# Extra TensorE matmuls ahead of the window sums in the second layer's aggregation

A Trainium2 kernel in raw Bass, reviewed for correctness before it was run.

## The reference

~~~python
import numpy as np
import jax
import jax.numpy as jnp
def _softmax(x, axis=-1):
    return jax.nn.softmax(x, axis=axis)
def _gelu(x):
    return jax.nn.gelu(x, approximate=True)
def _silu(x):
    return jax.nn.silu(x)
def _sigmoid(x):
    return jax.nn.sigmoid(x)
def _layernorm(x, axis=-1, eps=1e-05):
    m = jnp.mean(x, axis=axis, keepdims=True)
    v = jnp.var(x, axis=axis, keepdims=True)
    return (x - m) / jnp.sqrt(v + eps)
def _scatter_add(tgt, idx, src, axis=0):
    return tgt.at[idx].add(src)
def _segment_sum(src, seg, n):
    return jax.ops.segment_sum(src, seg, n)
kernel_name = 'mk_gnn_resnorm_d4_gnn_r16_048ff0'
def setup_inputs(seed: int=0):
    np.random.seed(seed)
    _w = jnp.asarray
    def _rec_inputs():
        import jax
        import jax.numpy as jnp
        _gk = jax.random.key(seed)
        x = -0.0002117 + 1 * jax.random.normal(jax.random.fold_in(_gk, 1), (6250, 256), jnp.float32)
        _s = jax.random.randint(jax.random.fold_in(_gk, 2), (50000,), 0, 6250, jnp.int32)
        _d = jax.random.randint(jax.random.fold_in(_gk, 3), (50000,), 0, 6250, jnp.int32)
        _loop = jnp.arange(6250, dtype=jnp.int32)
        src = jnp.concatenate([_s, _d, _loop])
        dst = jnp.concatenate([_d, _s, _loop])
        _o = jnp.argsort(dst, stable=True)
        src = src[_o]
        dst = dst[_o]
        edge_weight = jax.random.uniform(jax.random.fold_in(_gk, 14), (106250,), jnp.float32, 0.0, 1)
        edge_weight1 = jax.random.uniform(jax.random.fold_in(_gk, 15), (106250, 1), jnp.float32, 0.0, 1)
        return (x, src, dst, edge_weight, edge_weight1)
    x, src, dst, edge_weight, edge_weight1 = _rec_inputs()
    def _L0_gnn_setup():
        import jax, jax.numpy as jnp
        import numpy as np
        BN_EPS = 1e-05
        IDX = np.array([[0, 1, 2, 3, 4, 5, 6, 7], [1, 0, 3, 2, 5, 4, 7, 6], [2, 3, 0, 1, 6, 7, 4, 5], [3, 2, 1, 0, 7, 6, 5, 4], [4, 5, 6, 7, 0, 1, 2, 3], [5, 4, 7, 6, 1, 0, 3, 2], [6, 7, 4, 5, 2, 3, 0, 1], [7, 6, 5, 4, 3, 2, 1, 0]], dtype=np.int32)
        SIGN = np.array([[1, 1, 1, 1, 1, 1, 1, 1], [1, -1, 1, -1, 1, -1, -1, 1], [1, -1, -1, 1, 1, 1, -1, -1], [1, 1, -1, -1, 1, -1, 1, -1], [1, -1, -1, -1, -1, 1, 1, 1], [1, 1, -1, 1, -1, -1, -1, 1], [1, 1, 1, -1, -1, 1, -1, -1], [1, -1, 1, 1, -1, -1, 1, -1]], dtype=np.float32)
        def make_octonion_mul(kernel):
            in8, out = kernel.shape
            out8 = out // 8
            a = kernel.reshape(in8, 8, out8).transpose(1, 0, 2)
            blocks = jnp.asarray(SIGN)[:, :, None, None] * a[jnp.asarray(IDX)]
            return jnp.transpose(blocks, (1, 2, 0, 3)).reshape(8 * in8, out)
        key = jax.random.key(seed)
        ks = jax.random.split(key, 5)
        N, E, D_IN, D_OUT = (6250, 200000, 256, 256)
        stdv = float(np.sqrt(6.0 / (D_IN // 8 + D_OUT)))
        return {'x': jax.random.normal(ks[0], (N, D_IN), dtype=jnp.float32), 'weight': jax.random.uniform(ks[1], (D_IN // 8, D_OUT), dtype=jnp.float32, minval=-stdv, maxval=stdv), 'gamma': jnp.ones((D_OUT,), dtype=jnp.float32), 'beta': jnp.zeros((D_OUT,), dtype=jnp.float32), 'edge_weight': jax.random.uniform(ks[2], (E,), dtype=jnp.float32), 'edge_src': jax.random.randint(ks[3], (E,), 0, N, dtype=jnp.int32), 'edge_dst': jax.random.randint(ks[4], (E,), 0, N, dtype=jnp.int32)}
    _L0_gnn_all = _L0_gnn_setup()
    _L0_gnn_in = {k: v for k, v in _L0_gnn_all.items() if k in ('weight', 'gamma', 'beta')}
    del _L0_gnn_all
    def _L1_gnn_setup():
        import jax, jax.numpy as jnp
        import numpy as np
        BS = 512
        EMBED = 256
        NHEAD = 8
        HDIM = EMBED // NHEAD
        E = BS * BS
        def _xavier(key, shape):
            lim = float(np.sqrt(6.0 / (shape[0] + shape[1])))
            return jax.random.uniform(key, shape, jnp.float32, -lim, lim)
        key = jax.random.key(seed)
        ks = jax.random.split(key, 6)
        feats = jax.random.normal(ks[0], (BS, EMBED), jnp.float32)
        dst = jnp.repeat(jnp.arange(BS), BS)
        src = jnp.tile(jnp.arange(BS), BS)
        edge_index = jnp.stack([src, dst], axis=1).astype(jnp.int32)
        edge_attr = jnp.zeros((E, 1), jnp.float32)
        return {'feats': feats, 'edge_index': edge_index, 'edge_attr': edge_attr, 'Wq': _xavier(ks[1], (EMBED, EMBED)), 'bq': jnp.zeros((EMBED,), jnp.float32), 'Wk': _xavier(ks[2], (EMBED, EMBED)), 'bk': jnp.zeros((EMBED,), jnp.float32), 'Wv': _xavier(ks[3], (EMBED, EMBED)), 'bv': jnp.zeros((EMBED,), jnp.float32), 'Wo': _xavier(ks[4], (EMBED, EMBED)), 'bo': jnp.zeros((EMBED,), jnp.float32)}
    _L1_gnn_all = _L1_gnn_setup()
    _L1_gnn_in = {k: v for k, v in _L1_gnn_all.items() if k in ('Wq', 'bq', 'Wk', 'bk', 'Wv', 'bv', 'Wo', 'bo')}
    del _L1_gnn_all
    def _L2_gnn_setup():
        import jax, jax.numpy as jnp
        import numpy as np
        N = 1250
        E = 20000
        D_IN = 256
        HID = 64
        HEADS = 4
        D_OUT = 256
        EPS = 1e-05
        SLOPE = 0.2
        def _gat(x, src, dst, W, a_src, a_dst, b, heads, ch, concat):
            n = x.shape[0]
            h = (x @ W).reshape(n, heads, ch)
            es = (h * a_src).sum(-1)
            ed = (h * a_dst).sum(-1)
            e = jax.nn.leaky_relu(es[src] + ed[dst], SLOPE)
            m = jax.ops.segment_max(e, dst, num_segments=n)
            w = jnp.exp(e - m[dst])
            den = jax.ops.segment_sum(w, dst, num_segments=n)
            alpha = w / den[dst]
            msg = h[src] * alpha[:, :, None]
            out = jax.ops.segment_sum(msg, dst, num_segments=n)
            out = out.reshape(n, heads * ch) if concat else out.mean(axis=1)
            return out + b
        def _layernorm(x, g, b):
            mu = x.mean(-1, keepdims=True)
            v = ((x - mu) ** 2).mean(-1, keepdims=True)
            return (x - mu) * jax.lax.rsqrt(v + EPS) * g + b
        key = jax.random.key(seed)
        ks = jax.random.split(key, 10)
        def glorot(k, shape):
            fan_in, fan_out = (shape[0], int(np.prod(shape[1:])))
            s = np.sqrt(2.0 / (fan_in + fan_out)).astype(np.float32)
            return jax.random.normal(k, shape, dtype=jnp.float32) * s
        x = jax.random.normal(ks[0], (N, D_IN), dtype=jnp.float32)
        edge_index = jax.random.randint(ks[1], (2, E), 0, N, dtype=jnp.int64)
        return {'x': x, 'edge_index': edge_index, 'W1': glorot(ks[2], (D_IN, HEADS * HID)), 'a1_src': glorot(ks[3], (HEADS, HID)), 'a1_dst': glorot(ks[4], (HEADS, HID)), 'b1': jnp.zeros((HEADS * HID,), jnp.float32), 'ln_g': jnp.ones((HEADS * HID,), jnp.float32), 'ln_b': jnp.zeros((HEADS * HID,), jnp.float32), 'W2': glorot(ks[5], (HEADS * HID, D_OUT)), 'a2_src': glorot(ks[6], (1, D_OUT)), 'a2_dst': glorot(ks[7], (1, D_OUT)), 'b2': jnp.zeros((D_OUT,), jnp.float32)}
    _L2_gnn_all = _L2_gnn_setup()
    _L2_gnn_in = {k: v for k, v in _L2_gnn_all.items() if k in ('W1', 'a1_src', 'a1_dst', 'b1', 'ln_g', 'ln_b', 'W2', 'a2_src', 'a2_dst', 'b2')}
    del _L2_gnn_all
    def _L3_gnn_setup():
        import jax, jax.numpy as jnp
        import numpy as np
        N_NODES = 6250
        N_EDGES = 18750
        D = 256
        BN_EPS = 1e-05
        key = jax.random.key(seed)
        k1, k2, k3, k4 = jax.random.split(key, 4)
        x = jax.random.normal(k1, (N_NODES, D), dtype=jnp.float32)
        edge_index = jax.random.randint(k2, (2, N_EDGES), 0, N_NODES, dtype=jnp.int64)
        W = jax.random.normal(k3, (D, D), dtype=jnp.float32) / np.sqrt(D)
        b = jax.random.normal(k4, (D,), dtype=jnp.float32) * 0.01
        gamma = jnp.ones((D,), dtype=jnp.float32)
        beta = jnp.zeros((D,), dtype=jnp.float32)
        return {'x': x, 'edge_index': edge_index, 'W': W, 'b': b, 'gamma': gamma, 'beta': beta}
    _L3_gnn_all = _L3_gnn_setup()
    _L3_gnn_in = {k: v for k, v in _L3_gnn_all.items() if k in ('W', 'b', 'gamma', 'beta')}
    del _L3_gnn_all
    return {'x': x, 'src': src, 'dst': dst, 'edge_weight': edge_weight, 'edge_weight1': edge_weight1, 'L0_gnn_weight': _L0_gnn_in['weight'], 'L0_gnn_gamma': _L0_gnn_in['gamma'], 'L0_gnn_beta': _L0_gnn_in['beta'], 'L1_gnn_Wq': _L1_gnn_in['Wq'], 'L1_gnn_bq': _L1_gnn_in['bq'], 'L1_gnn_Wk': _L1_gnn_in['Wk'], 'L1_gnn_bk': _L1_gnn_in['bk'], 'L1_gnn_Wv': _L1_gnn_in['Wv'], 'L1_gnn_bv': _L1_gnn_in['bv'], 'L1_gnn_Wo': _L1_gnn_in['Wo'], 'L1_gnn_bo': _L1_gnn_in['bo'], 'L2_gnn_W1': _L2_gnn_in['W1'], 'L2_gnn_a1_src': _L2_gnn_in['a1_src'], 'L2_gnn_a1_dst': _L2_gnn_in['a1_dst'], 'L2_gnn_b1': _L2_gnn_in['b1'], 'L2_gnn_ln_g': _L2_gnn_in['ln_g'], 'L2_gnn_ln_b': _L2_gnn_in['ln_b'], 'L2_gnn_W2': _L2_gnn_in['W2'], 'L2_gnn_a2_src': _L2_gnn_in['a2_src'], 'L2_gnn_a2_dst': _L2_gnn_in['a2_dst'], 'L2_gnn_b2': _L2_gnn_in['b2'], 'L3_gnn_W': _L3_gnn_in['W'], 'L3_gnn_b': _L3_gnn_in['b'], 'L3_gnn_gamma': _L3_gnn_in['gamma'], 'L3_gnn_beta': _L3_gnn_in['beta']}
def reference(x, src, dst, edge_weight, edge_weight1, L0_gnn_weight, L0_gnn_gamma, L0_gnn_beta, L1_gnn_Wq, L1_gnn_bq, L1_gnn_Wk, L1_gnn_bk, L1_gnn_Wv, L1_gnn_bv, L1_gnn_Wo, L1_gnn_bo, L2_gnn_W1, L2_gnn_a1_src, L2_gnn_a1_dst, L2_gnn_b1, L2_gnn_ln_g, L2_gnn_ln_b, L2_gnn_W2, L2_gnn_a2_src, L2_gnn_a2_dst, L2_gnn_b2, L3_gnn_W, L3_gnn_b, L3_gnn_gamma, L3_gnn_beta):
    import jax
    import jax.numpy as jnp
    def _L0_gnn_ref(x, weight, gamma, beta, edge_weight, edge_src, edge_dst):
        import jax, jax.numpy as jnp
        import numpy as np
        BN_EPS = 1e-05
        IDX = np.array([[0, 1, 2, 3, 4, 5, 6, 7], [1, 0, 3, 2, 5, 4, 7, 6], [2, 3, 0, 1, 6, 7, 4, 5], [3, 2, 1, 0, 7, 6, 5, 4], [4, 5, 6, 7, 0, 1, 2, 3], [5, 4, 7, 6, 1, 0, 3, 2], [6, 7, 4, 5, 2, 3, 0, 1], [7, 6, 5, 4, 3, 2, 1, 0]], dtype=np.int32)
        SIGN = np.array([[1, 1, 1, 1, 1, 1, 1, 1], [1, -1, 1, -1, 1, -1, -1, 1], [1, -1, -1, 1, 1, 1, -1, -1], [1, 1, -1, -1, 1, -1, 1, -1], [1, -1, -1, -1, -1, 1, 1, 1], [1, 1, -1, 1, -1, -1, -1, 1], [1, 1, 1, -1, -1, 1, -1, -1], [1, -1, 1, 1, -1, -1, 1, -1]], dtype=np.float32)
        def make_octonion_mul(kernel):
            in8, out = kernel.shape
            out8 = out // 8
            a = kernel.reshape(in8, 8, out8).transpose(1, 0, 2)
            blocks = jnp.asarray(SIGN)[:, :, None, None] * a[jnp.asarray(IDX)]
            return jnp.transpose(blocks, (1, 2, 0, 3)).reshape(8 * in8, out)
        N = x.shape[0]
        hamilton = make_octonion_mul(weight)
        support = x @ hamilton
        msgs = edge_weight[:, None] * support[edge_src]
        out = jax.ops.segment_sum(msgs, edge_dst, num_segments=N)
        mean = jnp.mean(out, axis=0)
        var = jnp.var(out, axis=0)
        out = (out - mean) * jax.lax.rsqrt(var + BN_EPS) * gamma + beta
        return jnp.tanh(out)
    def _L1_gnn_ref(feats, edge_index, edge_attr, Wq, bq, Wk, bk, Wv, bv, Wo, bo):
        import jax, jax.numpy as jnp
        import numpy as np
        BS = 512
        EMBED = 256
        NHEAD = 8
        HDIM = EMBED // NHEAD
        E = BS * BS
        def _xavier(key, shape):
            lim = float(np.sqrt(6.0 / (shape[0] + shape[1])))
            return jax.random.uniform(key, shape, jnp.float32, -lim, lim)
        bs = feats.shape[0]
        scale = 1.0 / np.sqrt(HDIM)
        q = (feats @ Wq.T + bq).reshape(bs, NHEAD, HDIM).transpose(1, 0, 2)
        k = (feats @ Wk.T + bk).reshape(bs, NHEAD, HDIM).transpose(1, 0, 2)
        v = (feats @ Wv.T + bv).reshape(bs, NHEAD, HDIM).transpose(1, 0, 2)
        r, c = (edge_index[:, 0], edge_index[:, 1])
        qe = q[:, c, :]
        ke = k[:, r, :]
        ve = v[:, r, :]
        sim = jnp.einsum('hed,hed->eh', qe, ke) * scale
        m = jax.ops.segment_max(sim, c, num_segments=bs)
        p = jnp.exp(sim - m[c])
        s = jax.ops.segment_sum(p, c, num_segments=bs)
        attn = p / s[c]
        out_e = attn.T[..., None] * ve
        out_e = out_e.transpose(1, 0, 2).reshape(-1, NHEAD * HDIM)
        agg = jax.ops.segment_sum(out_e, c, num_segments=bs)
        return agg @ Wo.T + bo
    def _L2_gnn_ref(x, edge_index, W1, a1_src, a1_dst, b1, ln_g, ln_b, W2, a2_src, a2_dst, b2):
        import jax, jax.numpy as jnp
        import numpy as np
        N = 1250
        E = 20000
        D_IN = 256
        HID = 64
        HEADS = 4
        D_OUT = 256
        EPS = 1e-05
        SLOPE = 0.2
        def _gat(x, src, dst, W, a_src, a_dst, b, heads, ch, concat):
            n = x.shape[0]
            h = (x @ W).reshape(n, heads, ch)
            es = (h * a_src).sum(-1)
            ed = (h * a_dst).sum(-1)
            e = jax.nn.leaky_relu(es[src] + ed[dst], SLOPE)
            m = jax.ops.segment_max(e, dst, num_segments=n)
            w = jnp.exp(e - m[dst])
            den = jax.ops.segment_sum(w, dst, num_segments=n)
            alpha = w / den[dst]
            msg = h[src] * alpha[:, :, None]
            out = jax.ops.segment_sum(msg, dst, num_segments=n)
            out = out.reshape(n, heads * ch) if concat else out.mean(axis=1)
            return out + b
        def _layernorm(x, g, b):
            mu = x.mean(-1, keepdims=True)
            v = ((x - mu) ** 2).mean(-1, keepdims=True)
            return (x - mu) * jax.lax.rsqrt(v + EPS) * g + b
        loops = jnp.arange(N, dtype=edge_index.dtype)
        src = jnp.concatenate([edge_index[0], loops])
        dst = jnp.concatenate([edge_index[1], loops])
        h = _gat(x, src, dst, W1, a1_src, a1_dst, b1, HEADS, HID, True)
        h = jax.nn.relu(_layernorm(h, ln_g, ln_b))
        out = _gat(h, src, dst, W2, a2_src, a2_dst, b2, 1, D_OUT, False)
        return out
    def _L3_gnn_ref(x, edge_index, W, b, gamma, beta):
        import jax, jax.numpy as jnp
        import numpy as np
        N_NODES = 6250
        N_EDGES = 18750
        D = 256
        BN_EPS = 1e-05
        N = x.shape[0]
        xw = x @ W.T
        loops = jnp.arange(N, dtype=edge_index.dtype)
        src = jnp.concatenate([edge_index[0], loops])
        dst = jnp.concatenate([edge_index[1], loops])
        ones = jnp.ones(src.shape[0], dtype=xw.dtype)
        deg = jax.ops.segment_sum(ones, dst, num_segments=N)
        dinv = jnp.where(deg > 0, jax.lax.rsqrt(deg), 0.0)
        norm = dinv[src] * dinv[dst]
        msg = xw[src] * norm[:, None]
        out = jax.ops.segment_sum(msg, dst, num_segments=N) + b
        mean = jnp.mean(out, axis=0)
        var = jnp.var(out, axis=0)
        out = (out - mean) * jax.lax.rsqrt(var + BN_EPS) * gamma + beta
        out = jax.nn.relu(out)
        return out + x
    edge_index = jnp.stack([src, dst])
    edge_index_t = jnp.stack([src, dst], axis=1)
    x = _layernorm(x + _L0_gnn_ref(x, L0_gnn_weight, L0_gnn_gamma, L0_gnn_beta, edge_weight, src, dst), axis=-1)
    x = _layernorm(x + _L1_gnn_ref(x, edge_index_t, edge_weight1, L1_gnn_Wq, L1_gnn_bq, L1_gnn_Wk, L1_gnn_bk, L1_gnn_Wv, L1_gnn_bv, L1_gnn_Wo, L1_gnn_bo), axis=-1)
    x = _layernorm(x + _L2_gnn_ref(x, edge_index, L2_gnn_W1, L2_gnn_a1_src, L2_gnn_a1_dst, L2_gnn_b1, L2_gnn_ln_g, L2_gnn_ln_b, L2_gnn_W2, L2_gnn_a2_src, L2_gnn_a2_dst, L2_gnn_b2), axis=-1)
    x = _layernorm(x + _L3_gnn_ref(x, edge_index, L3_gnn_W, L3_gnn_b, L3_gnn_gamma, L3_gnn_beta), axis=-1)
    return x
_drawn_inputs = setup_inputs
def setup_inputs(seed=0):
    import zlib
    import numpy as np
    out = dict(_drawn_inputs(seed))
    spreads = {'L0_gnn_gamma': (1.0, 0.2),
     'L0_gnn_beta': (0.0, 0.1),
     'L1_gnn_bq': (0.0, 0.314),
     'L1_gnn_bk': (0.0, 0.8),
     'L1_gnn_bv': (0.0, 0.1),
     'L1_gnn_bo': (0.0, 0.1),
     'L2_gnn_b1': (0.0, 0.1),
     'L2_gnn_ln_g': (1.0, 0.2),
     'L2_gnn_ln_b': (0.0, 0.1),
     'L2_gnn_b2': (0.0, 0.1),
     'L3_gnn_gamma': (1.0, 0.2),
     'L3_gnn_beta': (0.0, 0.1)}
    factors = {'L3_gnn_b': 8.0}
    for name, (base, spread) in spreads.items():
        noise = np.random.default_rng([zlib.crc32(name.encode()), seed]).standard_normal(out[name].shape)
        drawn = base * np.exp(spread * noise) if base else spread * noise
        out[name] = jnp.asarray(drawn.astype(out[name].dtype))
    for name, factor in factors.items():
        out[name] = (out[name] * factor).astype(out[name].dtype)
    return out
~~~

## The kernel before

This version passed the check below.

Parts that the change does not touch are left out, as marked.

~~~python
import concourse.bass as bass
from concourse import mybir
from contextlib import ExitStack
F32 = mybir.dt.float32
I32 = mybir.dt.int32
BF16 = mybir.dt.bfloat16
ALU = mybir.AluOpType
ACT = mybir.ActivationFunctionType
AX = mybir.AxisListType
N, E, D = 6250, 106250, 256
NT = -(-N // 128)
NP = NT * 128
G = 16
NB = -(-((E + 127 * NT) // 128) // G)
TC = -(-NB * G // 128)
T = 128 * TC
GS = [G, G, 2 * G, 2 * G, G]
NBS = [-(-NB * G // n) for n in GS]
TS = 5 * [NB * G]
ROWS = -(-E // 128)
EP = (ROWS + 1) * 128
AW = 264
SETS = [4, 2, 4, 4, 4]
AHEAD = [2, 2, 4, 4, 4]
SLOT = [264, 520, 264, 264, 264]
WIDTH = [256, 512, 261, 257, 256]
VALS = [0, 256, 0, 0, 0]
SUMS = [256, 264, 261, 257, 256]
H1, H2 = 8, 4
HEADS = [0, H1, H2, 1, 0]
LOADS = [16, 5, 6, 2, 3]
BY_TILE = {"var": range(5), "std": range(5), "rr": (0, 1, 2, 4), "xn": range(5), "pre": (1, 2, 3),
           "xt": range(3), "xtc": range(3), "pj": range(3), "po": range(3), "nm": (3, 4)}
LEAD = 2
OHS = 16
GRP = 7
XS = 3 * GRP
CHUNK = 4
NCH = -(-NT // CHUNK)
BIG = 1.0e30
EPS = 1e-5
MKW = 513
LOOPS2 = 1250
LN2 = 0.6931471805599453
OCT_IDX = [[i ^ j for j in range(8)] for i in range(8)]
OCT_SIGN = [[1, 1, 1, 1, 1, 1, 1, 1], [1, -1, 1, -1, 1, -1, -1, 1], [1, -1, -1, 1, 1, 1, -1, -1],
            [1, 1, -1, -1, 1, -1, 1, -1], [1, -1, -1, -1, -1, 1, 1, 1], [1, 1, -1, 1, -1, -1, -1, 1],
            [1, 1, 1, -1, -1, 1, -1, -1], [1, -1, 1, 1, -1, -1, 1, -1]]
ds = bass.ds
def uses(L, k):
    return len(range(k // 4, NB, SETS[L]))
def ring_base(L, k):
    return sum(64 * uses(m, k) for m in range(L) if k < 4 * SETS[m])
def made_before(L):
    return sum(TS[m] // 4 for m in range(L) if HEADS[m] == 0)
def summed(L):
    return sum(TS[:L])
def past(L):
    return sum(NBS[1:L])
def late(L):
    return sum(NBS[2:L])
def fours(L):
    return sum(TS[1:L]) // 4
def weighed(L):
    return (0, 0, 2 * NB, 2 * NB + TS[2] // 4)[L]
def staged(L):
    return (NB + 1) * L
def masks(L, par):
    return sum(16 * (HEADS[m] + 1) * len(range(par, NBS[m], 2)) for m in range(1, L))
def through(name, L):
    return NT * sum(m in BY_TILE[name] for m in range(L))
def group_loads(L, g):
    per = lambda m, k: 0 if m == 2 else 1 + (m == 0 and k == NT // GRP - 1)
    done = 16 * sum(per(m, k) for m in range(min(L, 3)) for k in range(g, NT // GRP, 3) if g < 3)
    return done + 16 * (L - 2) if L > 2 else done
def reloads(L, g):
    return group_loads(L, g % 3) + 16 * len(range(g % 3, g + 1, 3)) + 16 * (L == 0 and g == NT // GRP - 1)
def group_stores(L, g):
    per = lambda m, k: (1, 1, 0)[m]
    return 16 * (sum(per(m, k) for m in range(L) for k in range(g % 3, NT // GRP, 3)) +
                 sum(per(L, k) for k in range(g % 3, g + 1, 3)))
def table_stores(L, n):
    per = (2, 1, 1, 0, 0)
    return 16 * (sum(per[m] * len(range(n % 4, NT, 4)) for m in range(L)) + per[L] * len(range(n % 4, n + 1, 4)))
def loaded(L):
    return 16 * sum(LOADS[:L + 1])
def wait(eng, sem, value):
    if isinstance(value, int) and value <= 0:
        return
    eng.wait_ge(sem, value)
def gate(eng, sem, value):
    wait(eng, sem, value)
    eng.nop(nofuse=True)
def gnn_kernel(nc, a, out):
    ctx = ExitStack()
    with ctx:
        def sb(name, shape, dt=F32):
            return ctx.enter_context(nc.sbuf_tensor(name, shape, dt))
        def sem(name):
            return ctx.enter_context(nc.semaphore(name))
        def dram(name, shape, dt=F32):
            return nc.dram_tensor(name, shape, dt).ap()
        src_p = dram("src_p", (EP,), I32)
        dst_p = dram("dst_p", (EP,), I32)
        ew_p = dram("ew_p", (EP,))
        xl = dram("xl", (128, D))
        x1 = dram("x1", (NP, D))
        x2 = dram("x2", (NP, D))
        x3 = dram("x3", (NP, D))
        kv_t = dram("kv_t", (NP, 512))
        q_t = dram("q_t", (NP, D), BF16)
        g1_t = dram("g1_t", (NP, 261))
        g2_t = dram("g2_t", (NP, 257))
        xs_t = dram("xs_t", (NP, D))
        relb_t = dram("relb_t", (T, 128), BF16)
        mk1 = dram("mk1", (T, MKW))
        link = dram("link", (T,))
        same_t = dram("same_t", (T,))
        table = [a["x"], kv_t, g1_t, g2_t, xs_t]
        acc = sb("acc", [128, (NT + 1) * AW])
        ring = sb("ring", [128, 64 * 264])
        aux = sb("aux", [128, 4096])
        relx = sb("relx", [128, 1024])
        oht = sb("oht", [128, 2, G * 128], BF16)
        ohc = sb("ohc", [128, OHS, 128])
        src_c = sb("src_c", [128, T + G], I32)
        rel_c = sb("rel_c", [128, T + G])
        blk_r = sb("blk_r", [1, T], I32)
        cneg_r = sb("cneg_r", [1, T], BF16)
        stage = sb("stage", [128, 4, G], I32)
        mk = sb("mk", [128, 2, MKW])
        sc = sb("sc", [128, 2, 128])
        fw = sb("fw", [128, 128])
        mx = sb("mx", [128, 128])
        first_in = sb("first_in", [128, 2, 2])
        selh = sb("selh", [128, 2, 8])
        sel_b = sb("sel_b", [128, 8 * (G + 1)])
        sel_w = sb("sel_w", [128, 4 * (2 * G + 1)])
        onesm = sb("onesm", [128, 128])
        csel = sb("csel", [128, 8])
        corr = sb("corr", [128, 2, 8])
        cl = sb("cl", [128, 4])
        wcol = sb("wcol", [128, 2, 2 * G])
        edp = sb("edp", [128, NT, 12])
        ident = sb("ident", [128, 128])
        iota = sb("iota", [128, 128])
        iota_p = sb("iota_p", [128, 1])
        ones = sb("ones", [1, 128])
        ones_b = sb("ones_b", [96, 128], BF16)
        half = sb("half", [128, 1])
        epsc = sb("epsc", [128, 1])
        rows = sb("rows", [1, 7, 144])
        fprow = sb("fprow", [1, 2, 144])
        srow = sb("srow", [1, 3, 144])
        cols = sb("cols", [128, 2, 4])
# ... lines 156 to 159 left out
        psum = ctx.enter_context(nc.psum_tensor("bank", [128, 8 * 512], F32))
# ... lines 161 to 163 left out
        AGP = [8, 3, 4, 4, 8]
        M0 = [None, banks[3], banks[6], banks[6], None]
        M1 = [None, banks[3], banks[7], banks[7], None]
        HEAD = [None, 128, 0, 0, None]
        TAIL = [None, 256, 128, 128, None]
        ONES = [None, 400, 272, 272, None]
        upper = lambda v_: v_.bitcast(BF16)[..., 1::2]
        acc3 = acc[:, :].rearrange("p (n w) -> p n w", w=AW)
        rflat = ring[:, :]
# ... lines 173 to 177 left out
        accb = acc[:, :].bitcast(BF16)
        q_at = lambda n, part: accb[:, 2 * AW * (n + 1) + D * part:2 * AW * (n + 1) + D * part + D]
        qw = aux[:, 0:2048].bitcast(BF16).rearrange("p (k w) -> p k w", k=16)
        same = aux[:, 2048:2048 + T]
# ... lines 182 to 252 left out
        X = view(XS, 256)
# ... lines 254 to 282 left out
        PASS = []
# ... lines 284 to 296 left out
        NODE = []
# ... lines 298 to 322 left out
        def softmax_batches(eng, L, body):
            U = 2
# ... lines 325 to 336 left out
        def batch_at(L, i, o):
            U = 2
# ... lines 339 to 349 left out
        def _(sp):
# ... lines 351 to 355 left out
            with nc.allow_non_contiguous_dma("one number of each row"):
# ... lines 357 to 362 left out
                sp.dma_start(first_i[ROWS - 1 - C6:ROWS - C6, 6:7],
                             dv[(ROWS - 1) * 128:(ROWS - 1) * 128 + 1].unsqueeze(0)).then_inc(s_first, 16)
            flat = lambda v: v.rearrange("(p e) -> p e", e=125)
            row = lambda v: v.rearrange("(o e) -> o e", o=1)
            for dst_v, name in ((dst_p, "dst"), (src_p, "src"), (ew_p, "edge_weight")):
                sp.dma_start(flat(dst_v[0:E]), flat(a[name])).then_inc(s_copy, 16)
# ... lines 369 to 376 left out
            for L in range(5):
                p, H, G = PASS[L], HEADS[L], GS[L]
                R = G * H
# ... lines 380 to 396 left out
                if L == 1:
                    sp.dma_start(same, same_t[:].rearrange("(o e) -> o e", o=1).to_broadcast([128, T])).then_inc(s_same, 16)
                col = lambda v: v.rearrange("(k p) -> p k", p=128)
                bc = lambda v, w, n: v.rearrange("(o w) -> o w", o=1).to_broadcast([n, w])
                def load(dst_v, src_v):
                    sp.dma_start(dst_v, src_v).then_inc(q["wl"], 16)
# ... lines 403 to 468 left out
                keep = [x1, x2, None, x3, out][L]
                group = lambda v, g, m: v[128 * GRP * g:128 * (GRP * g + m), :].rearrange("(t p) w -> p t w", p=128)
                NG = NT // GRP
                XV, cycle = (X, 3) if L < 3 else (X49, NG)
# ... lines 473 to 536 left out
        def _(pool):
# ... lines 538 to 543 left out
            pool.sem_inc(s_const, 1)
            g_.memset(ident[:, :], 0.0)
            g_.memset(selh[:, :, :], 0.0)
            g_.memset(sel_b[:, :], 0.0)
# ... lines 548 to 554 left out
            def ones_where(view_, pattern, base=0):
                g_.affine_select(out=view_, in_=view_, compare_op=ALU.not_equal, fill=1.0, base=base,
                                 pattern=pattern, channel_multiplier=1)
            ones_where(ident[:, :], [[-1, 128]])
            ones_where(selh[:, 0, :], [[-G, 8]])
            ones_where(selh[:, 1, :], [[-2 * G, 8]])
# ... lines 561 to 570 left out
            g_.memset(epsc[:, :], EPS)
            by_edge = lambda v: v.rearrange("(o e w) -> o e w", o=1, w=1)
            def fetch(dst_v, src_v, index):
                return g_.indirect_dma_start(out=dst_v, out_offset=None, in_=by_edge(src_v),
# ... lines 575 to 658 left out
        def _(act):
            barrier(act)
            for L in range(5):
                p, H, G = PASS[L], HEADS[L], GS[L]
                R = G * H
# ... lines 664 to 676 left out
                if H:
# ... lines 678 to 698 left out
                    def chain(i, o, scores, sums):
# ... lines 700 to 730 left out
                        R = n * H
# ... lines 732 to 752 left out
                if L in (0, 4):
                    zT = lambda c, oc: acc[:, c * CHUNK * AW + oc * wide(c):c * CHUNK * AW + (oc + 1) * wide(c)]
                    wide = lambda c: 128 * min(CHUNK, NT - c * CHUNK)
                    if L == 4:
                        act.wait_ge(q["wl"], loaded(L))
# ... lines 758 to 802 left out
                    if n is not None and L > 1:
                        act.wait_ge(q["var"], through("var", L) + n + 1)
                        act.activation(lnst[:, n % 16, 9:10], lnst[:, n % 16, 7:8], ACT.Sqrt, bias=epsc[:, 0:1])\
                            .then_inc(q["std"], 1)
                    n = tiles(s, 6)
                    if n is not None and L > 2:
                        act.wait_ge(q["nm"], through("nm", L) + n + 1)
                        act.activation(X49[:, n, :], X49[:, n, :], ACT.Identity, scale=lnst[:, n % 16, 10:11],
                                       bias=lnst[:, n % 16, 11:12]).then_inc(q["xn"], 1)
                    n = tiles(s, 7)
                    if n is not None and L == 3:
                        act.wait_ge(q["x3t"], n + 1)
                        wait(act, q["y"], n - 1)
                        act.activation(x3T[:, n % 2, :], banks[n % 2][:, 0:256], ACT.Copy).then_inc(q["x3c"], 1)
                    n = tiles(s, 8)
                    if n is not None and L == 3:
                        act.wait_ge(q["y"], n + 1)
                        act.activation(acc3[:, n, 0:256], banks[2 + n % 2][:, 0:256], ACT.Copy, scale=dcol[:, n:n + 1])\
                            .then_inc(q["xs"], 1)
                    n = tiles(s, 7 if L == 1 else 6)
                    if n is not None and L < 3:
                        act.wait_ge(q["xt"], through("xt", L) + n + 1)
                        wait(act, q["pj"], through("pj", L) + n - 1)
                        xb = banks[(2, 6, 0)[L] + n % 2]
                        if L == 2:
                            for k in range(2):
                                ins = act.activation(xt[:, n % 2, 128 * k:128 * k + 128], xb[:, 128 * k:128 * k + 128],
                                                     ACT.Relu, bias=cols[:, k, 1:2], scale=cols[:, k, 0:1])
                        else:
                            ins = act.activation(xt[:, n % 2, :], xb[:, 0:256], ACT.Copy)
                        ins.then_inc(q["xtc"], 1)
                    n = tiles(s, 8 if L == 1 else 7)
                    if n is not None and L < 3:
                        act.wait_ge(q["pj"], through("pj", L) + n + 1)
                        if n >= 4 and L > 0:
                            act.wait_ge(q[f"ps{n % 4}"], table_stores(L, n - 4))
                        ob = banks[4 + n % 2]
                        if L == 0:
                            act.activation(q_at(n, 0), banks[6 + n % 2][:, 0:256], ACT.Copy)\
                                .then_inc(q["q0"], 1)
                        else:
                            w1, Hn = (260, 4) if L == 1 else (257, 1)
                            act.activation(edp[:, n, 0:Hn], ob[:, w1:w1 + Hn], ACT.Copy)
                            act.activation(po1[:, n % 4, 0:w1], ob[:, 0:w1], ACT.Copy).then_inc(q["po"], 1)
                barrier(act)
        @block.tensor
        def _(pe):
            mm = nc.tensor.matmul
            tr = nc.tensor.transpose
            edos = [pe.alloc_register(f"scores_at{k}") for k in range(32)]
            pe.wait_ge(s_const, 2)
            pe.wait_ge(s_pd, 1)
            for c in range(TC):
                ins = mm(banks[c // 4][0:64, 128 * (c % 4):128 * (c % 4) + 128], firstb[:, c, :], ident[:, :],
                         start=True, stop=True)
            ins.then_inc(s_pp, 1)
            pe.wait_ge(s_pd, 3)
            mm(banks[2][:, 0:64], stw[0:64, :], ident[0:64, 0:64], start=True, stop=True).then_inc(s_pp, 1)
            def to_row(bank, vec):
                for c in range(TC):
                    w = min(128, T - 128 * c)
                    ins = mm(banks[bank + c // 4][0:1, 128 * (c % 4):128 * (c % 4) + w], vec[0:w, c:c + 1],
                             ident[0:w, 0:w], start=True, stop=True)
                return ins
            pe.wait_ge(s_pd, 4)
            to_row(0, bt).then_inc(s_pp, 1)
            pe.wait_ge(s_pd, 5)
            for c in range(3 * TC):
                which, c7 = divmod(c, TC)
                n = 128 if c7 < TC - 1 else T - 128 * (TC - 1)
                rows_v = (srcr, relr, ewr)[which]
                if c7 == 0 and which == 1:
                    pe.wait_ge(s_pd, 6)
                if c7 == 0 and which == 2:
                    pe.wait_ge(s_rows["ew"], 16 * TC)
                if c >= 2:
                    pe.wait_ge(s_prep_c, c - 1)
                tr(banks[4 + c % 2][:, 0:n], rows_v[0:n, c7, :], ident[0:n, 0:n]).then_inc(s_prep_t, 1)
            pe.wait_ge(s_pd, 7)
            to_row(2, fl[:, 0, :])
            to_row(6, fl[:, 1, :]).then_inc(s_pp, 1)
            barrier(pe)
            for L in range(5):
                p, H, G = PASS[L], HEADS[L], GS[L]
                R, HW = G * H, H * (G + 1)
                pe.sem_inc(p["agg"], 16 * AHEAD[L])
                rg = rings[L]
                vo, width, AB = VALS[L], SUMS[L], AGP[L]
                m0, m1, head, tail, ones_at = M0[L], M1[L], HEAD[L], TAIL[L], ONES[L]
                q = NODE[L]
                if L in (0, 1, 3):
                    pe.wait_ge(q["wl"], loaded(L))
                    for m in range({0: 3, 1: 1, 3: 1}[L]):
                        if m >= 2:
                            pe.wait_ge(q["wc"], m - 1)
                        for kc in range(2):
                            for oc in range(2):
                                ins = tr(banks[2 + m % 2][:, 256 * kc + 128 * oc:256 * kc + 128 * oc + 128],
                                         wraw[L][:, 2 * m + oc, 128 * kc:128 * kc + 128], ident[:, :])
                        ins.then_inc(q["wt"], 1)
                    pe.wait_ge(q["wc"], {0: 3, 1: 1, 3: 1}[L])
                def window_sum(slot, hot, k):
                    return mm(banks[k % AB][:, 0:width], ohc[:, hot, :], rg[:, slot, vo:vo + width], start=True, stop=True)
                if not H:
                    def add_batch(i, rset):
                        b = i * 4 + rset
                        for k in range(G):
                            slot = rset * G + k
                            if k % 4 == 0:
                                pe.wait_ge(p["wready"], b * (G // 4) + (k // 4 + 1 + made_before(L)))
                                pe.wait_ge(s_ring[slot // 4], i * 64 + (64 + ring_base(L, slot // 4)))
                                pe.wait_ge(p["added"], b * G + (k + 4 + summed(L)))
                            window_sum(slot, k % OHS, k).then_inc(p["agg"], 1)
                    four_batches(pe, L, add_batch)
                else:
                    if L == 1:
                        pe.sem_inc(p["qe"], 2)
                    if L == 2:
                        pe.sem_inc(p["qeg"], 4)
                    ub_mask = 16 * (H + 1)
                    def add_tiles(b, rset, k0, k1):
                        for k in range(k0, k1):
                            if k % 4 == 0:
                                if L < 3:
                                    pe.wait_ge(p["oc"], b * (G // 4) + (fours(L) + k // 4 + 1))
                                if L == 1 and k < 8:
                                    pe.wait_ge(p["wv"], b * 2 + (k // 4 + 1))
                                if L == 1 and k >= 8:
                                    pe.wait_ge(p["wa"], b * 2 + (k // 4 - 1))
                                if L > 1:
                                    pe.wait_ge(p["wv"], b * (G // 4) + (weighed(L) + k // 4 + 1))
                            free = 8 if L == 1 and k == 0 else 9 - AB
                            pe.wait_ge(p["added"], b * G + (k + free + summed(L)))
                            window_sum(rset * G + k, k % OHS, k).then_inc(p["agg"], 1)
                    def load_places(b, par):
                        at_ = 16 * par if L == 1 else 0
                        pe.load(edos[at_:at_ + G], blk_r[0:1, ds(b * G, G)])
                    def dest_scores(b, par):
                        gate(pe, p["oht"], b + (past(L) + 1))
                        gate(pe, p["z"], b + (late(L) + 1))
                        for k in range(tiles_of(L, b)):
                            at_ = pe.snap(edos[k], min_val=0, max_val=NT - 1) * 12
                            ins = mm(qe[par][:, 3 * k * H:3 * k * H + 3 * H], turned[L][par][:, 128 * k:128 * k + 128],
                                     ed_hi[:, ds(at_, 3 * H)], start=True, stop=True)
                        ins.then_inc(p["qeg"], 1)
                    def dest_rows(b, par, r):
                        if r == 0:
                            gate(pe, p["oht"], b + (past(L) + 1))
                        pe.wait_ge(p["prod"], b * 4 + r + 1)
                        for j in range(4):
                            k = 4 * r + j
                            if j == 0:
                                pe.wait_ge(p[f"qw{r}"], b * 64 + 64)
                            to, hot = qe4[r % 2][:, 256 * j:256 * j + 256], oht[:, par, 128 * k:128 * k + 128]
                            at_ = pe.snap(edos[16 * par + k], min_val=0, max_val=NT - 1) * (2 * AW)
                            mm(to, hot, accb[:, ds(at_ + 2 * AW, D)], start=True, stop=False)
                            mm(to, hot, accb[:, ds(at_ + (2 * AW + D), D)], start=False, stop=False)
                            ins = mm(to, hot, qw[:, k, :], start=False, stop=True)
                        ins.then_inc(p["qe"], 1)
                    if L > 1:
                        gate(pe, p["es"], L - 1)
                    load_places(0, 0)
                    if L == 1:
                        dest_rows(0, 0, 0)
                        dest_rows(0, 0, 1)
                    else:
                        dest_scores(0, 0)
                    def batch(i, o, scores, sums):
                        b, _, _, par, ub = batch_at(L, i, o)
                        c, cset, _, _, _ = batch_at(L, i, o - 1)
                        nb, _, _, npar, _ = batch_at(L, i, o + 1)
                        feed = scores and (not isinstance(b, int) or b + 1 < NBS[L])
                        n, nc_ = tiles_of(L, b), tiles_of(L, c)
                        R, HW = n * H, H * (n + 1)
                        sel = sel_b if n == 16 else sel_w
                        fp_at = 1 if short(L, b) else 0
                        def sums_of(k0, k1):
                            if sums:
                                add_tiles(c, cset, k0, min(k1, nc_))
                        def turn_scores():
                            gate(pe, p["w"], b + (past(L) + 2))
                            if L == 1:
                                gate(pe, p["red"], b * 4 + 4)
                                tr(m0[0:R, 0:128], sc[:, par, 0:R], ident[:, :]).then_inc(p["st"], 1)
                                return
                            gate(pe, p["s"], b + (late(L) + 1))
                            gate(pe, p[f"mk{par}"], ub * ub_mask + (masks(L, par) + ub_mask))
                            mm(m0[0:R, 0:128], sc[:, par, 0:R], ident[:, :], start=True, stop=False)
                            mm(m0[0:R, 0:128], ident[0:R, 0:R], mk[0:R, par, 385:513], start=False, stop=True)\
                                .then_inc(p["st"], 1)
                        def tails_of():
                            gate(pe, p["fwd"], b + 1)
                            mm(m1[0:1, tail:tail + HW], fw[0:R, 127:128], sel[0:R, 0:HW], start=True, stop=False)
                            mm(m1[0:1, tail:tail + HW], ones[0:1, 0:1], fprow[0:1, fp_at, 0:HW], start=False, stop=True)
                        def heads_of():
                            gate(pe, p["ch1"], b + 1)
                            mm(m1[0:1, head:head + R], mx[0:R, 0:1], ident[0:R, 0:R], start=True, stop=True)\
                                .then_inc(p["row"], 1)
                        def rows_of():
                            gate(pe, p["ch1"], b + (past(L) + 1))
                            mm(m1[0:1, head:head + R], mx[0:R, 0:1], ident[0:R, 0:R], start=True, stop=True)
                            mm(m1[0:1, tail:tail + HW], mx[0:R, 127:128], sel[0:R, 0:HW], start=True, stop=False)
                            mm(m1[0:1, tail:tail + HW], ones[0:1, 0:1], fprow[0:1, fp_at, 0:HW], start=False, stop=True)\
                                .then_inc(p["row"], 1)
                        def cols_of():
                            gate(pe, p["ch2"], b + (past(L) + 1))
                            mm(m1[0:R, ones_at - 8:ones_at - 7], rows[0:1, 3, 0:R], ones[0:1, 0:1], start=True, stop=True)
                            mm(m1[0:R, ones_at - 7:ones_at - 6], rows[0:1, 4, 0:R], ones[0:1, 0:1], start=True, stop=True).then_inc(p["col"], 1)
                        def turn_back():
                            gate(pe, p["px"], b + (past(L) + 1))
                            tr(m0[:, 128:128 + R], px[0:R, :], ident[0:R, 0:R])
                            mm(m1[:, ones_at:ones_at + H], onesm[0:R, :], csel[0:R, 0:H], start=True, stop=True)\
                                .then_inc(p["pb"], 1)
                        if L == 1:
                            sums_of(0, 2)
                            if scores:
                                dest_rows(b, par, 2)
                            sums_of(2, 4)
                            if scores:
                                dest_rows(b, par, 3)
                            sums_of(4, 8)
                            if feed:
                                load_places(nb, npar)
                            sums_of(8, 9)
                            if scores:
                                turn_scores()
                            sums_of(9, 10)
                            if scores:
                                tails_of()
                                heads_of()
                            sums_of(10, 14)
                            if scores:
                                cols_of()
                            sums_of(14, 16)
                            if feed:
                                dest_rows(nb, npar, 0)
                            if scores:
                                turn_back()
                            if feed:
                                dest_rows(nb, npar, 1)
                        else:
                            sums_of(0, 16)
                            if scores:
# ... lines 1046 to 1064 left out
                if L in (0, 4):
                    wide = lambda c: 128 * min(CHUNK, NT - c * CHUNK)
                    for s in range(NCH + 1 if L == 0 else NCH):
                        if s < NCH:
# ... lines 1069 to 1074 left out
                            for kc in range(2):
                                for j in range(wide(c) // 128):
                                    ins = tr(banks[2 * (c % 2) + kc][:, 128 * j:128 * j + 128],
                                             acc3[:, c * CHUNK + j, 128 * kc:128 * kc + 128], ident[:, :])
                            ins.then_inc(q["ta"], 1)
                        if s >= 1 and L == 0:
# ... lines 1081 to 1085 left out
                            for oc in range(2):
                                for kc in range(2):
                                    ins = mm(banks[4 + 2 * (c % 2) + oc][:, 0:w], wout[:, kc, 128 * oc:128 * oc + 128],
                                             aT[:, c % 2, kc, 0:w], start=kc == 0, stop=kc == 1)
                            ins.then_inc(q["z"], 1)
                for s in range(NT + 12):
                    n = tiles(s, 0)
                    if n is not None and L in (0, 4):
# ... lines 1094 to 1096 left out
                        for oc in range(2):
                            o = c * CHUNK * AW + oc * wide(c) + 128 * j
                            ins = tr(banks[n % 2][:, 128 * oc:128 * oc + 128], acc[:, o:o + 128], ident[:, :])
                        ins.then_inc(q["bt"], 1)
                    if n is not None and L == 1:
                        pe.wait_ge(q["pre"], through("pre", L) + n + 1)
                        wait(pe, q["ptc"], n - 1)
                        for k in range(2):
                            ins = tr(banks[n % 2][:, 128 * k:128 * k + 128], pre[:, n % 2, 128 * k:128 * k + 128],
                                     ident[:, :])
                        ins.then_inc(q["pt"], 1)
                    n = tiles(s, 1)
                    if n is not None and L == 1:
# ... lines 1110 to 1112 left out
                        for k in range(2):
                            ins = mm(yb, preT[:, n % 2, 128 * k:128 * k + 128], wout[:, k, :], start=k == 0,
                                     stop=k == 1)
                        ins.then_inc(q["y"], 1)
                    n = tiles(s, 7)
                    if n is not None and L == 3:
                        pe.wait_ge(q["xn"], through("xn", L) + n + 1)
                        wait(pe, q["x3c"], n - 1)
                        for k in range(2):
                            ins = tr(banks[n % 2][:, 128 * k:128 * k + 128], X49[:, n, 128 * k:128 * k + 128],
                                     ident[:, :])
                        ins.then_inc(q["x3t"], 1)
                    n = tiles(s, 8)
                    if n is not None and L == 3:
                        pe.wait_ge(q["x3c"], n + 1)
                        wait(pe, q["xs"], n - 1)
                        for k in range(2):
                            ins = mm(banks[2 + n % 2][:, 0:256], x3T[:, n % 2, 128 * k:128 * k + 128], wout[:, k, :],
                                     start=k == 0, stop=k == 1)
                        ins.then_inc(q["y"], 1)
                    n = tiles(s, 7 if L == 1 else 6)
                    if n is not None and L < 3:
# ... lines 1135 to 1137 left out
                        for k in range(2):
                            ins = tr(xb[:, 128 * k:128 * k + 128], X[:, n % XS, 128 * k:128 * k + 128], ident[:, :])
                        ins.then_inc(q["xt"], 1)
                    n = tiles(s, 8 if L == 1 else 7)
                    if n is not None and L < 3:
# ... lines 1143 to 1150 left out
                        for k in range(2):
                            ins = mm(ob[:, 0:w1], xv[:, 128 * k:128 * k + 128], wproj[:, k, 0:w1],
                                     start=k == 0, stop=k == 1)
                        if L == 0:
                            qb = banks[6 + n % 2][:, 0:256]
                            for k in range(2):
                                mm(qb, xv[:, 128 * k:128 * k + 128], wproj[:, k, 512:768], start=k == 0, stop=False)
                            ins = mm(qb, ones_b[0:96, :], bq3[0:96, :], start=False, stop=True)
                        ins.then_inc(q["pj"], 1)
                barrier(pe)
        @block.vector
        def _(dve):
# ... lines 1163 to 1296 left out
            for L in range(5):
                p, H, G = PASS[L], HEADS[L], GS[L]
                R, HW = G * H, H * (G + 1)
# ... lines 1300 to 1374 left out
                else:
# ... lines 1376 to 1378 left out
                    if L == 2:
                        dve.sem_inc(p["z"], 2)
                    per_head = lambda row: row.rearrange("p (h t) -> p h t", h=H)
                    v.memset(fprow[:, :, :], 0.0)
                    v.memset(rows[:, :, :], -2.0 * BIG)
                    dve.drain()
                    v.memset(per_head(fprow[0:1, 0, 0:HW])[:, :, 0:1], -BIG)
                    if L > 1:
                        part = lambda s: edp[:, :, H * s:H * s + H]
                        tt(part(1), part(0), upper(part(0)), ALU.subtract)
                        dve.drain()
# ... lines 1390 to 1408 left out
                    def scores_of(b, rset, use, par):
                        n = tiles_of(L, b)
                        R = n * H
# ... lines 1412 to 1430 left out
                    def scan_backward(b, par):
                        dve.wait_ge(p["fwd"], b + 1)
                        v.tensor_tensor_scan(out=mx[0:R, ::-1], data0=mk[0:R, par, 1:129][:, ::-1],
                                             data1=fw[0:R, ::-1], initial=-BIG, op0=ALU.add, op1=ALU.max)\
                            .then_inc(p["ch1"], 1)
                    first_rows = lambda k, w: per_head(rows[0:1, k, 0:w])
                    broken = lambda b, o, n: cneg_r[0:1, ds(b * G + o, n)].unsqueeze(1).to_broadcast([1, H, n])
                    def rows_forward(b, par):
                        dve.wait_ge(p["row"], b + 1)
# ... lines 1440 to 1475 left out
                    def ch1(b, par, ub):
                        R = tiles_of(L, b) * H
# ... lines 1478 to 1485 left out
                    def ch2(b, par):
                        G_, last = tiles_of(L, b), short(L, b)
                        R, HW = G_ * H, H * (G_ + 1)
                        nb = lambda o, n: cneg_r[0:1, ds(b * G + o, n)].unsqueeze(1).to_broadcast([1, H, n])
                        head = per_head(m1[0:1, hd:hd + R])
                        onw, at_ = (5, 2) if last else (0, par)
# ... lines 1492 to 1510 left out
                    def ch3(b, par):
                        R = tiles_of(L, b) * H
# ... lines 1513 to 1547 left out
                    def batch(i, o, scores, sums):
# ... lines 1549 to 1564 left out
                        def add_and_prepare(g, n):
                            if not sums:
                                return
                            make = (lambda k: weigh(c, cset, k, 2)) if L == 2 else (lambda k: hot_some(c, cp, k, 2))
                            add(4 * g, 4 * g + 1)
                            if n is not None:
# ... lines 1571 to 1688 left out
                if L in (0, 4):
                    wide = lambda c: 128 * min(CHUNK, NT - c * CHUNK)
                    zT = lambda c, oc: acc[:, c * CHUNK * AW + oc * wide(c):c * CHUNK * AW + (oc + 1) * wide(c)]
                    if L == 4:
                        dve.wait_ge(q["wl"], loaded(L))
# ... lines 1694 to 1744 left out
                    dve.sem_inc(q["w"], 1)
                slot = (lambda n: X[:, n % XS, :]) if L < 3 else (lambda n: X49[:, n, :])
                stat = lambda n, i, j: lnst[:, n % 16, i:j]
                first = 2 if L == 1 else 1
                def resid_ready(n):
# ... lines 1750 to 1823 left out
_INS = ["x", "src", "dst", "edge_weight", "L0_gnn_weight", "L0_gnn_gamma", "L0_gnn_beta",
# ... lines 1825 to 1827 left out
def kernel(**inputs):
# ... lines 1829 to 1833 left out
    for name in _INS:
        arr = _np.ascontiguousarray(inputs[name])
        arrays[f"in_{name}"] = arr
        args[name] = nc.dram_tensor(f"in_{name}", arr.shape, mybir.dt.from_np(arr.dtype), kind="ExternalInput").ap()
    out = nc.dram_tensor("out_0", (N, D), F32, kind="ExternalOutput").ap()
# ... lines 1839 to 1842 left out
~~~

## The change

The second layer's aggregation leaves TensorE idle between window sums while it waits for one-hots, weights and the adds into `acc`, and an idle array drops to its slow clock. The change issues small bf16 matmuls in those gaps, with a per-tile count from `FILL`, so the array stays busy and the real matmuls run at the fast clock. The filler reads the constant identity and writes columns 264 to 511 of the aggregation bank. The window sum of this layer covers only columns 0 to 263, so nothing ever reads the filler's result.

~~~diff
--- before.py
+++ after.py
@@ -31,8 +31,9 @@
 LOADS = [16, 5, 6, 2, 3]
 BY_TILE = {"var": range(5), "std": range(5), "rr": (0, 1, 2, 4), "xn": range(5), "pre": (1, 2, 3),
            "xt": range(3), "xtc": range(3), "pj": range(3), "po": range(3), "nm": (3, 4)}
 LEAD = 2
+FILL = [14, 0, 0, 0] + 4 * [6] + 8 * [3]
 OHS = 16
 GRP = 7
 XS = 3 * GRP
 CHUNK = 4
@@ -919,10 +920,17 @@
                         pe.sem_inc(p["qe"], 2)
                     if L == 2:
                         pe.sem_inc(p["qeg"], 4)
                     ub_mask = 16 * (H + 1)
+                    spare = lambda k: banks[k % AB][:, 264:512]
+                    filler = ident[:, :].bitcast(BF16)
+                    def fill(k, count):
+                        for _ in range(count):
+                            mm(spare(k), filler[:, 0:128], filler[:, 0:248], start=True, stop=True)
                     def add_tiles(b, rset, k0, k1):
                         for k in range(k0, k1):
+                            if L == 1:
+                                fill(k, FILL[k])
                             if k % 4 == 0:
                                 if L < 3:
                                     pe.wait_ge(p["oc"], b * (G // 4) + (fours(L) + k // 4 + 1))
                                 if L == 1 and k < 8:
~~~

## The check

The check is the build for the chip, then a run in the instruction-level simulator with its race detector on. The run must end, and the outputs must be finite and agree with the reference within bounds. The ways it can end:

A. it passes
B. a data race: two accesses to the same memory (SBUF, PSUM or DRAM) that nothing orders, a PSUM bank conflict among them
C. a semaphore race: a wait that different increments can meet, or an increment or clear that is not ordered with a wait and can change what the wait sees
D. deadlock or hang: instructions wait on each other for ever, whether the build finds the cycle, the simulator stops, or the run times out
E. NaN or inf turns up in an output or on the way
F. wrong values: finite, but they differ from the reference by more than the check allows
G. a read of memory that was never written or still holds another tile's data, or an access out of bounds
H. the build refuses the kernel: no space, an operand or instruction that the hardware rules do not allow, or a check of the builder such as low-precision accumulation
I. the chip stops the program with an error

## The review, before the run

**Operands.** `filler = ident[:, :].bitcast(BF16)` views 128 fp32 columns as 256 bf16 columns. The slices `0:128` and `0:248` fit. The values are the halves of 0.0 and 1.0, so they are finite. `ident` is complete before PE starts (`pe.wait_ge(s_const, 2)`). The output is 248 fp32 columns, and 264 + 248 = 512 stays within one bank. Safe.

**Indices.** `FILL` has 1 + 3 + 4 + 8 = 16 entries, `GS[1]` is 16, and only `L == 1` uses the list. Safe.

**Written bits.** Each filler has `start=True`, which clears the bank's bits but not its data. Window sums are single matmuls with `start=True, stop=True`. The three-part accumulation of `dest_rows` goes to `qe4`, and the chain uses `banks[3]`. No open group lives in banks 0 to 2. Safe.

**Semaphores.** The filler neither increments nor waits. Existing counts are unchanged, and no new cycle of waits can arise.

**Numerics.** The columns are disjoint: `SUMS[1]` is 264 and `spare` starts at 264. No result reads the spare columns.

**Bank ownership.** This place deserves the least trust. `AGP[1]` is 3, so tile k uses bank k % 3, which tile k-3 used before it. The engine that adds tile k-3 into `acc` reads that bank and then raises `p["added"]`. The only guard is `pe.wait_ge(p["added"], b * G + (k + free + summed(L)))`, with `free` 6 for k > 0 and 8 for k = 0. The thresholds fit a head start of 8: `k + 6` means k-2 tiles of this batch are added, so tile k-3 is finished. At k = 0 the 8 means the whole previous batch is added, because its tile 15 also used bank 0.

`fill(k, FILL[k])` is placed above every one of these waits. When it runs, the latest such guarantee comes from tile k-1: `k + 5`, so tiles up to k-4 are added. Tile k-3, in the very bank the filler writes, is not covered.

- k = 5: PE passed k = 4 at `b*G + 10`, so tiles 0 and 1 are added. Then `window_sum(4)` is issued, and six fillers go into bank 2. Tile 2 sits in bank 2, and its add may be running. The wait that covers it, `b*G + 11`, comes only after the fillers.
- k = 4: the last wait was `b*G + 9`, so tile 0 is done. The fillers write bank 1, where tile 1 may still be read. `dest_rows(b, par, 3)` stands between, but its visible waits on `prod` and `qw3` do not name that add.
- k = 0: fourteen fillers go into bank 0 before the wait that would show the previous tile 15 added. Intermediate `dest_rows` and `turn_back` waits may cover this case by accident.
- k = 8 to 15: three fillers each, with the same one-tile gap. From k = 5 on, many fillers follow `window_sum(k-1)` directly.

Disjoint columns do not help. The Trainium skill's PSUM page says that two engines on one bank and 32-partition quadrant at once collide even at different columns, and that guards must go by bank. The filler writes all 128 partitions, so all four quadrants are exposed. It is also meant to run exactly while PE would be blocked, which includes the time when the adder is behind.

**Could it still pass?** It could if the detector compares bytes only, or if it judges real overlap in time and the adds stay far ahead. The adder's body is not fully shown. Nothing visible orders that read before `fill(5)`, though, and a check by ordering at bank granularity would report it.

**Remedy.** Put the fillers after the `added` wait of the same tile, or aim them at a bank that no other engine can be reading.

A 0.23, B 0.69, C 0.01, D 0.01, E 0.01, F 0.01, G 0.01, H 0.02, I 0.01

Forecast: B.

## The result

The version failed with a data race.

~~~text
PsumBankConflict: PSUM bank conflict (core 0): PE WRITE(bank) and the earlier DVE READ(bank) both use PSUM bank 1, partitions 0-31, and nothing orders them: the earlier instruction is DVE instruction #2320 and engine PE is only synchronized with DVE instructions through #2318. Two engines may not access one 2048-byte PSUM bank within the same 32-partition quadrant at the same time, reads included and whether or not their bytes overlap (here partitions 0-127 on DVE and 0-127 on PE): the bank is one single-ported RAM per partition and the hardware does not arbitrate. On trn2 the NEFF runs to completion and NRT reports TRAINIUM_NC_ERROR_TYPE_PSUM_COLLISION (NRT_EXEC_COMPLETED_WITH_ERR, code 1004), a colliding read can return corrupted data and a colliding Activation or DVE write is mostly dropped; measured for every pairing of a PE write, an Activation read or write and a DVE read or write in one block, clean across quadrants and across banks. Order the two with a semaphore wait, or put them on different banks. (neuron-cc's scheduler fences such pairs, in a pass concourse does not run; Tile serializes the accesses to each PSUM bank.)
Prior Instruction I-31216 : DVE TensorScalarPtr out=[dt.float32@acc_set:R[DVE_tmp_31214][[13200, 128], [1, 264]]] in=[dt.float32@acc_set:R[DVE_tmp_31214][[13200, 128], [1, 264]], dt.float32@aux_set:R[DVE_tmp_31221][[4096, 128], [1, 1]], dt.float32@bank_set+512:[[4096, 128], [1, 264]]] op0=AluOpType.mult reverse0=False op1=AluOpType.add reverse1=False apply_transpose=False is_tensor_scalar_addr=False is_scalar_tensor_tensor=True is_tensor_tensor_scan=False negate_second_output=False  update:S[added]++1
Current Instruction I-11603 :  PE Matmult out=[dt.float32@bank_set+776:[[4096, 128], [1, 248]]] in=[dt.bfloat16@ident_set:[[256, 128], [1, 248]], dt.bfloat16@ident_set:[[256, 128], [1, 128]]] start_tensor_calc=True stop_tensor_calc=True tile_size=(128, 128) tile_position=(0, 0) 
~~~

## The repair

A later version passed the same check. Against the failing version:

~~~diff
--- before.py
+++ after.py
@@ -915,38 +915,39 @@
                                 pe.wait_ge(p["added"], b * G + (k + 4 + summed(L)))
                             window_sum(slot, k % OHS, k).then_inc(p["agg"], 1)
                     four_batches(pe, L, add_batch)
                 else:
                     if L == 1:
                         pe.sem_inc(p["qe"], 2)
                     if L == 2:
                         pe.sem_inc(p["qeg"], 4)
                     ub_mask = 16 * (H + 1)
-                    spare = lambda k: banks[k % AB][:, 264:512]
                     filler = ident[:, :].bitcast(BF16)
-                    def fill(k, count):
+                    def fill(bank, count):
                         for _ in range(count):
-                            mm(spare(k), filler[:, 0:128], filler[:, 0:248], start=True, stop=True)
+                            mm(bank[:, 0:256], filler[:, 0:128], filler[:, :], start=True, stop=True)
                     def add_tiles(b, rset, k0, k1):
                         for k in range(k0, k1):
+                            free = 8 if L == 1 and k == 0 else 9 - AB
                             if L == 1:
-                                fill(k, FILL[k])
+                                pe.wait_ge(p["added"], b * G + (k + free + summed(L)))
+                                fill(banks[k % AB], FILL[k])
                             if k % 4 == 0:
                                 if L < 3:
                                     pe.wait_ge(p["oc"], b * (G // 4) + (fours(L) + k // 4 + 1))
                                 if L == 1 and k < 8:
                                     pe.wait_ge(p["wv"], b * 2 + (k // 4 + 1))
                                 if L == 1 and k >= 8:
                                     pe.wait_ge(p["wa"], b * 2 + (k // 4 - 1))
                                 if L > 1:
                                     pe.wait_ge(p["wv"], b * (G // 4) + (weighed(L) + k // 4 + 1))
-                            free = 8 if L == 1 and k == 0 else 9 - AB
-                            pe.wait_ge(p["added"], b * G + (k + free + summed(L)))
+                            if L > 1:
+                                pe.wait_ge(p["added"], b * G + (k + free + summed(L)))
                             window_sum(rset * G + k, k % OHS, k).then_inc(p["agg"], 1)
                     def load_places(b, par):
                         at_ = 16 * par if L == 1 else 0
                         pe.load(edos[at_:at_ + G], blk_r[0:1, ds(b * G, G)])
                     def dest_scores(b, par):
                         gate(pe, p["oht"], b + (past(L) + 1))
                         gate(pe, p["z"], b + (late(L) + 1))
                         for k in range(tiles_of(L, b)):
                             at_ = pe.snap(edos[k], min_val=0, max_val=NT - 1) * 12
~~~

## Which parts matter

Each of these was run through the same check:

- only the part of the repair at lines 924 to 932 (from `spare = lambda k: banks[k % AB][:, 264:512]`) of the failing version: passed the check

## Why

**The fault.** `fill(k, FILL[k])` stands at the top of each trip of `add_tiles`, above that trip's wait on `added`. It calls `mm(spare(k), ...)`, where `spare` is `banks[k % AB][:, 264:512]`. Those columns lie beside the window sum's 264 columns, but in the same bank.

**Which reads are unordered.** `AGP[1]` is 3, so tiles k and k-3 share a bank. The vector engine reads tile k-3 there, adds it into `acc` and raises `added`. The wait that covers this read is `pe.wait_ge(p["added"], b * G + (k + free + summed(L)))`, with `free = 9 - 3 = 6` for k > 0.

The thresholds fit a head start of 8. The value for k then means k-2 adds of this batch, which are tiles 0 to k-3. When the filler for k issues, the last such wait was the one for k-1, which covers tiles only up to k-4. The add of tile k-3 is the one that no `added` wait covers by then. Before some trips, such as k = 4 and k = 10, PE also passes other waits, and the printed code does not show whether those cover the add; before k = 5, 7 or 13 it passes none.

**The tool's message.** The filler's output is `bank_set+776`, and 776 = 512 + 264, so it lies in bank 1 at column 264. The earlier instruction reads 264 columns at `bank_set+512`, writes `acc_set` and ends with `update:S[added]++1`, so it is such an add. PE was synchronized through #2318 and the read is #2320.

A filler in bank 1 needs k % 3 = 1 and a count above zero. `FILL[1]` is 0, so k is 4, 7, 10 or 13. The message does not say which of these it was, or in which batch.

**The repair.** For `L == 1` the new code computes `free` first and runs `pe.wait_ge(p["added"], b * G + (k + free + summed(L)))` before `fill(banks[k % AB], FILL[k])`. PE now writes the bank only after the add of tile k-3 has raised `added`. For k = 0, `free` is 8, so the whole previous batch is added before the fourteen fillers. This is a real order between the two engines, so it cures the race and does not merely silence the check.

The run of lines 924 to 932 alone passed. That part holds the new early wait, the new `fill` and the removal of `spare`. The rest of the repair drops the old `free` line and puts the later wait under `if L > 1`. It only removes a second, identical wait for `L == 1`, and the run shows it is not needed.

**The changed columns.** Within lines 924 to 932 the filler also moves from columns 264 to 511 to columns 0 to 255 and widens from 248 to 256. No run separates this from the wait. It cannot be the cure, since the bank and the partitions stay the same and the tool counts conflicts "whether or not their bytes overlap". It is harmless to the values only because the wait precedes it and `window_sum`, with `start=True`, overwrites those columns afterwards. Keeping the old `spare` columns and moving only the wait should be enough: not run.

**Not settled.** Whether the k = 0 fillers would also have been reported is open. No timing is shown, so the gain in speed is open too. After the repair the fillers can no longer run during the wait for `added`, only before the waits for `oc`, `wv` and `wa` and the sum.

## On a chip

Yes, whenever the two accesses overlap in time: the Trainium skill's PSUM page reports that a TensorE write beside a VectorE read of one bank and quadrant, even at disjoint columns, raised `PSUM_COLLISION` on trn2 and that colliding reads mostly return wrong data. Here that read feeds the add into `acc`, so sums of the second layer could be wrong and the run would end with status 1004. How often the filler meets a running add on a chip was not measured.

## The review in hindsight

The review forecast B with the right cause. The deciding step was to compare the place of `fill` with the `added` wait and count: "the latest such guarantee comes from tile k-1: `k + 5`, so tiles up to k-4 are added". It also refused the argument from disjoint columns: "Disjoint columns do not help."

It worked k = 5 in bank 2 as the clearest case, while the tool reported bank 1. Its k = 4 case is one of the four trips that fit, and the mechanism is the same. It was cautious about k = 4 because `dest_rows(b, par, 3)` stands between, and noted that the waits visible there do not name the add.

One step went further than the shown code. "No open group lives in banks 0 to 2" rests on `qe4`, whose definition is left out. Nothing came of it.

Its first remedy, to put the fillers after the `added` wait of the same tile, is what the repair does. Its second, another bank, was not run.

## What to carry to other kernels

A dummy matmul whose result nobody reads still writes a PSUM bank. Guard it like a real write to that bank, because by the Trainium skill's PSUM page two engines collide by bank and 32-partition quadrant, not by column. When an instruction is put above an existing wait, work out what the previous trip's wait already guarantees, and check whether the last reader of that bank is inside it.
